# A change to a kernel

A Trainium2 kernel in raw Bass for eight cores. Each change is traced through the code before it is run; then its result is given, and at the end why.

## The inputs

From the reference program:

~~~python
kernel_name = 'mk_adaln_d1_jaxref_1024_9fa5e2'
~~~

The reference program's inputs, by name, type and shape, before any split over the cores:

~~~text
L0_attn_x: float32 [8, 4096, 1024]
L0_attn_ln_gamma: float32 [1024]
L0_attn_ln_beta: float32 [1024]
L0_attn_W_in: float32 [1024, 4096]
L0_attn_b_in: float32 [4096]
L0_attn_conv_w: float32 [4, 2048]
L0_attn_conv_b: float32 [2048]
L0_attn_W_x: float32 [2048, 96]
L0_attn_W_dt: float32 [64, 2048]
L0_attn_b_dt: float32 [2048]
L0_attn_A_log: float32 [2048, 16]
L0_attn_D: float32 [2048]
L0_attn_W_out: float32 [2048, 1024]
L0_attn_b_out: float32 [1024]
L0_ffn_w1: float32 [4096, 1024]
L0_ffn_b1: float32 [4096]
L0_ffn_w2: float32 [1024, 4096]
L0_ffn_b2: float32 [1024]
L0_c: float32 [8, 1024]
L0_wmod: float32 [1024, 6144]
~~~

## The kernel

This version passes the check below. Parts that the changes do not touch are left out, as marked.

~~~python
import contextlib
import numpy as np
import concourse.bass as bass
import concourse.mybir as mybir
from concourse.bass_utils import run_bass_kernel_spmd
from concourse.alu_op_type import AluOpType as OP
F32 = mybir.dt.float32
BF16 = mybir.dt.bfloat16
AF = mybir.ActivationFunctionType
MAGIC = float(3 * 2 ** 22)
L = 4096
DM = 1024
DI = 2048
NS = 16
DTR = 64
HID = 4096
SEC = 512
NSEC = L // SEC
SS = 1024
LENGTH = [512, 1024, 1024, 1024, 512]
NCH = len(LENGTH)
FIRST = [sum(LENGTH[:_c]) // SEC for _c in range(NCH)]
CHUNK = [_c for _c in range(NCH) for _ in range(LENGTH[_c] // SEC)]
BCOL = [512, 0, 0, 0, 0]
G = DI // 128
FT = DM // 128
HT = HID // 128
EPS = 1e-5
PAIR = 2 * FT * 128 + 4 * 128
NU = NCH * G * NS
GU = G * NS
STEPS = {"mod": 0, "in": 108, "rs": 26, "out": 106}
def phase_steps(p):
    if p[0] == "mod":
        return {0: 16, 1: 32}[p[1]]
    return STEPS[p[0]]
PROLOGUE = [("mod", 0), ("in", 0)]
STRETCHES = [(GU - 22, [("in", 1), ("in", 2)]), (22, [("in", 3, 0, 20)]),
             (3 * GU + 10, [("in", 3, 20, 200), ("in", 4), ("mod", 1), ("in", 5), ("rs", 0), ("out", 0), ("in", 6),
                       ("out", 1), ("out", 2), ("in", 7), ("out", 3), ("out", 4)]),
             (GU - 10, [("out", 5), ("out", 6)])]
EPILOGUE = [("out", 7)]
ORDER = list(dict.fromkeys(PROLOGUE + [p[:2] for _n, ps in STRETCHES for p in ps] + EPILOGUE))
BEFORE = {ORDER[i]: ORDER[i - 1] if i else None for i in range(len(ORDER))}
BESIDE = []
for _n, _ps in STRETCHES:
    _all = [(p[:2], i) for p in _ps for i in range(phase_steps(p)) if len(p) == 2 or p[2] <= i < p[3]]
    for _u in range(_n):
        BESIDE.append(_all[len(_all) * _u // _n:len(_all) * (_u + 1) // _n])
FILLS = {"in": "AD" + "AD" + "ADD" * G + "A" + "A" * G,
         "out": "D" * FT + "AD" + "A" * HT + "D" * FT,
         "rs": "A" * FT}
LOADS = {"in": G, "out": FT + 16 + 16, "rs": 16}
F0, W0, LN0 = {}, {}, {}
EMPTIED = ""
_w = _l = 0
for _p in ORDER:
    F0[_p], W0[_p], LN0[_p] = len(EMPTIED), _w, _l
    if _p[0] == "mod":
        EMPTIED += "A" * (16 if _p[1] == 0 else 32)
        _w += 8 if _p[1] == 0 else 16
    else:
        EMPTIED += FILLS[_p[0]]
        _w += LOADS[_p[0]] if _p != ("in", 0) else 0
        _l += {"in": 2, "out": 1, "rs": 0}[_p[0]]
def emptied(f):
    return EMPTIED[:f + 1].count(EMPTIED[f])
EMPTIED_N = [emptied(_f) for _f in range(len(EMPTIED))]
MOD_LOADS = {W0[("mod", _k)] + _j for _k in range(2) for _j in range(8 + 8 * _k)}
LOADED_N = [sum(1 for _v in range(_u % 3, _u + 1, 3) if (_v in MOD_LOADS) == (_u in MOD_LOADS)) for _u in range(_w)]
PIECES = [("w1", j) for j in range(HT)] + [("w2", j) for j in range(HT)]
PIECE_AT = [12 * _k for _k in range(21)]
PIECE_AT += [GU + 5 * _k for _k in range(len(PIECES) + 1 - len(PIECE_AT))]
def piece(u):
    k = sum(1 for v in PIECE_AT if v <= u) - 1
    return k, u - PIECE_AT[k]
def build_program():
    nc = bass.Bass("TRN2", target_bir_lowering=False)
    def din(name, shape):
        return nc.dram_tensor(name, shape, F32, kind="ExternalInput").ap()
    def scratch(name, shape):
        return nc.dram_tensor(name, shape, BF16, kind="Internal").ap()
    xs = din("xs", [NSEC, 128, FT, SEC])
    win = din("win", [128, G * 2048])
    v_taps = din("v_taps", [128, G * 4])
    Wx = din("Wx", [128, G * 128])
    Wdt = din("Wdt", [DTR, DI])
    A_log_t = din("A_log_t", [128, G * NS])
    D_diag = din("D_diag", [128, G * 128])
    W_out = din("W_out", [128, FT * G * 128])
    w1T = din("w1T", [128, HT * FT * 128])
    w2T = din("w2T", [128, FT * HT * 128])
    wmod = din("wmod", [128, 48 * 1024])
# ... lines 94 to 104 left out
    outT = nc.dram_tensor("outT", [DM, L], F32, kind="ExternalOutput").ap()
# ... lines 106 to 113 left out
    PREP_SRC = {"w1": w1T, "w2": w2T}
    PREP_DST = {"w1": w1q_bf, "w2": w2q_bf}
    st = contextlib.ExitStack()
    def sb(name, shape, dtype):
        return st.enter_context(nc.sbuf_tensor(name, shape, dtype))
    def ring(name, n, shape, dtype):
        return [sb(f"{name}{i}", shape, dtype) for i in range(n)]
    c_ones = sb("c_ones", [128, 128], BF16)
    c_eye = sb("c_eye", [128, 128], BF16)
# ... lines 123 to 142 left out
    c_ca1 = sb("c_ca1", [128, FT], F32)
    c_s16cb = sb("c_s16cb", [128, FT], F32)
    c_b16sb = sb("c_b16sb", [128, FT], F32)
    c_eps = sb("c_eps", [128, 1], F32)
# ... lines 147 to 155 left out
    b_modv = sb("b_modv", [128, 48], F32)
# ... lines 157 to 160 left out
    r1f = r1.bitcast(F32)
    r2 = b_u[:, G * SEC:(G + FT) * SEC]
    r3 = b_u[:, (G + FT) * SEC:]
    b_t2 = sb("b_t2", [128, FT * SEC], BF16)
    p_rows = b_t2[0:96, 0:256].bitcast(F32)
    b_x1 = sb("b_x1", [128, FT * SEC], BF16)
    pr_f = b_x1[:, 0:2048].bitcast(F32)
    pr_b = [b_x1[:, 2048 + i * 1024:3072 + i * 1024] for i in range(2)]
    b_m = sb("b_m", [128, SEC], BF16)
    b_v = sb("b_v", [128, SEC], F32)
    b_r = sb("b_r", [128, SEC], BF16)
    b_s = sb("b_s", [128, 7168], BF16)
    r_uraw = [b_s[:, i * 512:(i + 1) * 512] for i in range(2)]
    r_th = [b_s[:, 1024 + i * 1024:2048 + i * 1024].bitcast(F32) for i in range(2)]
    r_sr = [b_s[:, 3072 + i * 512:3584 + i * 512] for i in range(2)]
    r_sp = [b_s[:, i * 1024:(i + 1) * 1024].bitcast(F32) for i in range(3)]
    b_dt = b_s[0:64, 4096:4608]
    b_B = b_s[0:16, 4608:5120]
    b_C = b_s[0:16, 5120:5632]
    r_xt = [b_s[:, i * 1024:(i + 1) * 1024].bitcast(F32) for i in range(3)]
# ... lines 181 to 193 left out
    ps_dA = [st.enter_context(nc.psum_tensor(f"ps_dA{i}", [128, SS], F32)) for i in range(2)]
    ps_y = st.enter_context(nc.psum_tensor("ps_y", [128, SS], F32))
    ps_w = [st.enter_context(nc.psum_tensor(f"ps_w{i}", [128, SEC], F32)) for i in range(2)]
    def sem(name):
        return st.enter_context(nc.semaphore(name))
    s_const = sem("s_const")
    s_cast = sem("s_cast")
# ... lines 201 to 206 left out
    s_pd = sem("s_pd")
# ... lines 208 to 212 left out
    s_fill = sem("s_fill")
    s_evA = sem("s_evA")
    s_evD = sem("s_evD")
    s_half = sem("s_half")
    s_wl = [sem(f"s_wl{i}") for i in range(3)]
    s_wm = [sem(f"s_wm{i}") for i in range(3)]
    s_sq = sem("s_sq")
    s_ln = sem("s_ln")
    s_d = sem("s_d")
    s_z = sem("s_z")
    s_x = sem("s_x")
    s_xb = sem("s_xb")
    s_t2 = sem("s_t2")
    s_t2st = sem("s_t2st")
    s_xn = sem("s_xn")
    s_th = sem("s_th")
    s_srst = [sem(f"s_srst{i}") for i in range(2)]
    s_sust = sem("s_sust")
    s_xd = sem("s_xd")
    s_bcst = sem("s_bcst")
    s_sp = sem("s_sp")
    s_dl = sem("s_dl")
# ... lines 235 to 252 left out
    s_st = sem("s_st")
    s_tmp = sem("s_tmp")
    s_ymm = sem("s_ymm")
    s_yD = sem("s_yD")
    s_yv = sem("s_yv")
    s_yg = sem("s_yg")
    s_ygst = [sem(f"s_ygst{i}") for i in range(2)]
    N_CONST = 11
    N_CAST = 5
    SUMS, PAIRS, XDBL, DTS = 0, 4, 4 + 3 * G, 5 + 3 * G
    OUTS, SUM3, W1S, W2S = 0, FT, FT + 2, FT + 2 + HT
    def wait_empty(eng, f):
        eng.wait_ge(s_evA if EMPTIED[f] == "A" else s_evD, EMPTIED_N[f])
    def wait_used(eng, wl):
        p = [q for q in ORDER if W0[q] <= wl and q != ("in", 0)][-1]
        j = wl - W0[p]
        if p[0] == "mod":
            eng.wait_ge(s_fill, F0[p] + 2 * j + 2)
        elif p[0] == "in":
            eng.wait_ge(s_fill, F0[p] + PAIRS + 3 * j + 3)
        elif p[0] == "rs":
            eng.wait_ge(s_fill, F0[p] + j // 2 + 1)
        elif j < FT:
            eng.wait_ge(s_fill, F0[p] + OUTS + j + 1)
        elif j < FT + 16:
            eng.wait_ge(s_fill, F0[p] + W1S + 2 * (j - FT) + 2)
        elif j % 2 == 0:
            eng.wait_ge(s_half, p[1] * FT + (j - FT - 16) // 2 + 1)
        else:
            eng.wait_ge(s_fill, F0[p] + W2S + (j - FT - 16) // 2 + 1)
    def wait_loaded(eng, wl):
        eng.wait_ge((s_wm if wl in MOD_LOADS else s_wl)[wl % 3], 16 * LOADED_N[wl])
    def wait_r1_free(eng, p):
        b = BEFORE[p]
        while b is not None and b[0] in ("mod", "rs"):
            b = BEFORE[b]
        if b is None:
            return
        if b[0] == "in":
            eng.wait_ge(s_du, 8 * (b[1] + 1))
            eng.wait_ge(s_sust, 64 * (b[1] + 1))
        else:
            eng.wait_ge(s_fill, F0[b] + W2S + FT)
    def in_before(p):
        return sum(1 for q in ORDER[:ORDER.index(p)] if q[0] == "in")
    def out_before(p):
        return sum(1 for q in ORDER[:ORDER.index(p)] if q[0] == "out")
    def sp_program(sp):
        for dst, src in ((c_A, A_log_t), (c_gam, v_gamma), (c_bet, v_beta), (c_biu, v_b_in_u),
                         (c_44b, v_b_dt), (p_bout, v_b_out), (c_b1h, v_b1), (p_b2, v_b2), (p_vc, v_c),
                         (p_rows, v_rows), (c_taps, v_taps)):
            sp.dma_start(out=dst[:], in_=src).then_inc(s_const, 16)
        def load_w(wl, src):
            if wl >= 3:
                wait_used(sp, wl - 3)
            sp.dma_start(out=r_w[wl % 3][:, 0:src.shape[1]], in_=src).then_inc(s_wl[wl % 3], 16)
        def inp(s, i):
            p = ("in", s)
            c = CHUNK[s]
            t0 = (s - FIRST[c]) * SEC
            if i == 0:
                wait_r1_free(sp, p)
                for q in range(4):
                    sp.dma_start(out=r1f[:, q * 1024:(q + 1) * 1024],
                                 in_=xs[s, :, 2 * q:2 * q + 2, :].rearrange("p f t -> p (f t)")).then_inc(s_x, 16)
            if i in (10, 14, 18) or (37 <= i < 76 and (i - 28) % 3 == 0):
                j = (i - 10) // 4 if i < 28 else (i - 28) // 3
                if s == 0:
                    sp.wait_ge(s_win[j], 16)
                    sp.wait_ge(s_tap, j + 1)
                    sp.dma_start(out=win_bf[:, j * PAIR:(j + 1) * PAIR], in_=w_in0[j]).then_inc(s_winst, 16)
                else:
                    if s == 1 and j == 0:
                        sp.wait_ge(s_winst, 16 * G)
                    load_w(W0[p] + j, win_bf[:, j * PAIR:(j + 1) * PAIR])
            if i == 23:
                sp.wait_ge(s_t2, 4 * s + 4)
                sp.dma_start(out=t2_hbm[s], in_=b_t2[:]).then_inc(s_t2st, 16)
            if 38 <= i < 86 and (i - 38) % 3 == 0:
                j = (i - 38) // 3
                sp.wait_ge(s_evD, EMPTIED_N[F0[p] + PAIRS + 3 * j + 1])
                sp.dma_start(out=g_hbm[c][j, :, 3, t0:t0 + SEC], in_=r_sr[j % 2]).then_inc(s_srst[j % 2], 16)
            if 48 <= i < 86 and (i - 48) % 12 == 0:
                j = (i - 48) // 12
                sp.wait_ge(s_evD, EMPTIED_N[F0[p] + PAIRS + 3 * (4 * j + 3) + 2])
                sp.dma_start(out=g_hbm[c][4 * j:4 * j + 4, :, 2, t0:t0 + SEC].rearrange("g p t -> p g t"),
                             in_=r1[:, 4 * j * SEC:(4 * j + 4) * SEC].rearrange("p (g t) -> p g t", t=SEC)
# ... lines 340 to 351 left out
            if 93 <= i < 108 and i % 2 == 1:
# ... lines 353 to 355 left out
                sp.dma_start(out=g_hbm[c][2 * k:2 * k + 2, :, 1, t0:t0 + SEC].rearrange("g p t -> p g t"),
                             in_=r3[:, o:o + 2 * SEC].rearrange("p (g t) -> p g t", t=SEC)
                             ).then_inc(s_dust[k % 2], 16)
        def rs(i):
            if i < 16:
                if i == 0:
                    for k in range(2):
                        sp.wait_ge(s_pst[k], 16 * len(PIECES) // 2)
                load_w(W0[("rs", 0)] + i, w2q_bf[:, i * 2048:(i + 1) * 2048])
        def outp(s, i):
            p = ("out", s)
            if i == 0:
# ... lines 368 to 370 left out
                for k in range(2):
                    sp.wait_ge(s_ygst[k], 16 * (G // 2) * (CHUNK[s] + 1))
                sp.wait_ge(s_t2st, 16 * in_before(p))
                for q in range(4):
                    sp.dma_start(out=r1[:, q * 2048:(q + 1) * 2048],
                                 in_=yg_hbm[s, :, 4 * q:4 * q + 4, :].rearrange("p g t -> p (g t)")
                                 ).then_inc(s_ygl, 16)
                sp.dma_start(out=b_t2[:], in_=t2_hbm[s]).then_inc(s_ygl, 16)
            if i < 16 and i % 2 == 0:
                load_w(W0[p] + i // 2, wout_bf[:, (i // 2) * 2048:(i // 2 + 1) * 2048])
            if i in (1, 2, 3) or (7 <= i < 16 and i % 2 == 1):
                m = i - 1 if i < 4 else (i - 1) // 2
                k = FT * s + m
                if m == 0:
                    sp.wait_ge(s_dl, G * in_before(p))
                if k >= 3:
                    wait_empty(sp, F0[p] + m - 3 if m >= 3 else F0[("out", s - 1)] + FT + m - 3)
                sp.dma_start(out=r_xt[k % 3], in_=xs[s, :, m, :]).then_inc(s_xt[k % 3], 16)
            if i in (22, 24, 26) or (39 <= i < 65 and i % 2 == 1):
                j = (i - 22) // 2 if i < 30 else (i - 33) // 2
# ... lines 391 to 402 left out
        def bg(p, i):
            if p[0] == "in":
                inp(p[1], i)
            elif p[0] == "out":
                outp(p[1], i)
            elif p[0] == "rs":
                rs(i)
        def load_BC(dst, row, c, q, t0, t1, done):
            sp.dma_start(out=dst[:, 2 * q * SS:(2 * q + 2) * SS].rearrange("p (n t) -> p n t", t=SS)
                         [:, :, BCOL[c] + t0:BCOL[c] + t1],
                         in_=bc_hbm[c][row:row + 1, 2 * q:2 * q + 2, t0:t1].broadcast_to((128, 2, t1 - t0))
                         ).then_inc(done[q], 16)
        def load_B(c, q):
            if c >= 1:
                sp.wait_ge(s_bt, (c - 1) * GU + (G - 1) * NS + 2 * q + 2)
            load_BC(b_B16, 0, c, q, SEC if c == 1 else 0, LENGTH[c], s_B)
        def load_C(c, q):
            if c >= 1:
                sp.wait_ge(s_tmp, (c - 1) * GU + (G - 1) * NS + 2 * q + 2)
            load_BC(b_C16, 1, c, q, SEC if c == 1 else 0, LENGTH[c], s_C)
# ... lines 423 to 485 left out
        for i in range(2):
            sp.wait_ge(s_ost[i], 16 * 4 * NSEC)
    def act_program(act):
        act.wait_ge(s_const, 16 * (N_CONST))
        act.activation(p_t[0][:], p_vc[:], AF.Tanh, scale=0.5).then_inc(s_aexp, 1)
        act.activation(st_h[:], c_A[:], AF.Exp).then_inc(s_aexp, 1)
        def mean(f, ln):
            act.wait_ge(s_fill, f + 1)
            act.activation(b_m[:], ps_w[f % 2][:], AF.Identity, scale=1.0 / DM)
            act.activation(b_v[:], ps_w[f % 2][:], AF.Square, scale=1.0 / DM).then_inc(s_evA, 1)
        def log_var(f, ln):
            act.wait_ge(s_evD, EMPTIED_N[f + 1])
            act.activation(b_v[:], b_v[:], AF.Ln, bias=c_eps[:]).then_inc(s_ln, 1)
        def rstd(ln):
            act.wait_ge(s_ln, 2 * ln + 1)
            act.activation(b_r[:], b_v[:], AF.Exp, scale=-0.5).then_inc(s_ln, 1)
        def mod(part, i):
            p = ("mod", part)
            n = 8 if part == 0 else 16
            if 7 <= i < 7 + n:
                for k in range(2):
                    m = 2 * (i - 7) + k
                    f = F0[p] + m
                    act.wait_ge(s_fill, f + 1)
                    act.activation(b_modv[:, 16 * part + m:16 * part + m + 1], ps_w[f % 2][:, 0:1], AF.Identity,
                                   scale=0.5).then_inc(s_evA, 1)
        def inp(s, i):
            p = ("in", s)
            f0 = F0[p]
            ln = LN0[p]
            if 3 <= i < 11:
                q, kind = divmod(i - 3, 2)
                src = r1f[:, q * 1024:(q + 1) * 1024]
                if kind == 0:
                    act.wait_ge(s_x, 64 * (s + 1))
                    act.activation(r2[:, q * 1024:(q + 1) * 1024], src, AF.Identity).then_inc(s_xb, 1)
                else:
                    if q == 0 and in_before(p) >= 1:
                        for k in range(2):
                            act.wait_ge(s_dlst[k], 16 * 4 * in_before(p))
                            act.wait_ge(s_dust[k], 16 * 4 * in_before(p))
                    act.activation(r3[:, q * 1024:(q + 1) * 1024], src, AF.Square).then_inc(s_sq, 1)
            if i == 11:
                mean(f0 + SUMS, ln)
            if i == 13:
                log_var(f0 + SUMS, ln)
            if i == 14:
                rstd(ln)
            if 16 <= i < 24:
                q, kind = divmod(i - 16, 2)
                if kind == 0:
                    act.wait_ge(s_z, 2 * ln + 1 + q // 2)
                    if q == 0:
                        if in_before(p) >= 1:
                            act.wait_ge(s_t2st, 16 * in_before(p))
                        if s == 0:
                            act.wait_ge(s_pd, 10)
                    for ft in (2 * q, 2 * q + 1):
                        a = act.activation(b_t2[:, ft * SEC:(ft + 1) * SEC], r2[:, ft * SEC:(ft + 1) * SEC],
                                           AF.Identity, scale=c_ca1[:, ft:ft + 1], bias=b_modv[:, ft:ft + 1])
                    a.then_inc(s_t2, 1)
                else:
                    act.wait_ge(s_t2, 4 * s + q + 1)
                    act.activation(r3[:, q * 1024:(q + 1) * 1024], b_t2[:, q * 1024:(q + 1) * 1024],
                                   AF.Square).then_inc(s_sq, 1)
            if i == 25:
                mean(f0 + SUMS + 2, ln + 1)
            if i == 27:
                log_var(f0 + SUMS + 2, ln + 1)
            if i == 28:
                rstd(ln + 1)
            if 30 <= i < 34:
                q = i - 30
                act.wait_ge(s_z, 2 * ln + 3 + q // 2)
                for ft in (2 * q, 2 * q + 1):
                    t = r2[:, ft * SEC:(ft + 1) * SEC]
                    a = act.activation(t, t, AF.Identity, scale=c_gam[:, ft:ft + 1], bias=c_bet[:, ft:ft + 1])
                a.then_inc(s_xn, 1)
            if 35 <= i < 83 and (i - 35) % 3 == 0:
                j = (i - 35) // 3
                f = f0 + PAIRS + 3 * j
                act.wait_ge(s_fill, f + 1)
                act.activation(st_halo[s % 2][:, 3 * j:3 * j + 3], ps_w[f % 2][:, SEC - 3:SEC], AF.Identity,
                               bias=c_biu[:, j:j + 1])
                act.activation(r_uraw[j % 2], ps_w[f % 2][:], AF.Identity, bias=c_biu[:, j:j + 1]).then_inc(s_evA, 1)
            if 36 <= i < 84 and (i - 36) % 3 < 2:
                j, kind = divmod(i - 36, 3)
                f = f0 + PAIRS + 3 * j + 1 + kind
                act.wait_ge(s_fill, f + 1)
                k = 2 * (G * s + j) + kind
                if k >= 2:
                    act.wait_ge(s_evD, EMPTIED_N[f - 3] if j >= 1 else EMPTIED_N[f0 + SUMS + 3])
                act.activation(r_th[kind], ps_w[f % 2][:], AF.Tanh, scale=0.5).then_inc(s_th, 1)
            if i == 86:
                f = f0 + XDBL
                act.wait_ge(s_fill, f + 1)
                if in_before(p) >= 1:
                    act.wait_ge(s_bcst, 32 * in_before(p))
                if out_before(p) >= 1:
                    for k in range(2):
                        act.wait_ge(s_ost[k], 16 * 4 * out_before(p))
                act.activation(b_B, ps_w[f % 2][64:80, :], AF.Identity, scale=0.5)
                act.activation(b_C, ps_w[f % 2][96:112, :], AF.Identity, scale=0.5).then_inc(s_xd, 1)
                act.activation(b_dt, ps_w[f % 2][0:64, :], AF.Identity, scale=0.5).then_inc(s_evA, 1)
            if 88 <= i < 106:
                k = i - 90
                if 0 <= k < G:
# ... lines 593 to 596 left out
                    o = (k // 2 % 2 * 2 + k % 2) * SEC
                    act.activation(r3[:, o:o + SEC], r_sp[k % 3], AF.Ln, bias=c_one[:]).then_inc(s_dl, 1)
                k = i - 89
                if 0 <= k < G:
                    act.wait_ge(s_evA, EMPTIED_N[f0 + DTS + k])
                    act.activation(r_sp[k % 3], r_sp[k % 3], AF.Exp, scale=-1.0, bias=c_44[:]).then_inc(s_sp, 1)
                k = i - 88
                if 0 <= k < G:
                    f = f0 + DTS + k
                    act.wait_ge(s_fill, f + 1)
                    if k == 0:
                        act.wait_ge(s_evD, EMPTIED_N[f0 + PAIRS + 3 * G - 1])
                    act.activation(r_sp[k % 3], ps_w[f % 2][:], AF.Relu, scale=-1.0, bias=c_44b[:, k:k + 1]
                                   ).then_inc(s_evA, 1)
        def rs(i):
            if i >= 6 and i % 2 == 0 and i < 22:
                m = (i - 6) // 2
                f = F0[("rs", 0)] + m
                act.wait_ge(s_fill, f + 1)
                act.activation(c_rs[:, m:m + 1], ps_w[f % 2][:, 0:1], AF.Identity).then_inc(s_evA, 1)
        def outp(s, i):
            p = ("out", s)
            f0 = F0[p]
            ln = LN0[p]
            if 5 <= i < 21 and i % 2 == 1:
                m = (i - 5) // 2
                k = FT * s + m
                act.wait_ge(s_xt[k % 3], 16 * (k // 3 + 1))
                act.activation(r_xt[k % 3], r_xt[k % 3], AF.Identity, bias=c_gabo[:, m:m + 1]).then_inc(s_xc, 1)
            if 9 <= i < 22 and (i - 9) % 4 == 0:
                q = (i - 9) // 4
                act.wait_ge(s_evD, EMPTIED_N[f0 + 2 * q + 1])
                if q == 0:
                    for k in range(2):
                        act.wait_ge(s_dlst[k], 16 * 4 * in_before(p))
                        act.wait_ge(s_dust[k], 16 * 4 * in_before(p))
                act.activation(r3[:, q * 1024:(q + 1) * 1024], b_x1[:, q * 1024:(q + 1) * 1024],
                               AF.Square).then_inc(s_sq, 1)
            if i == 22:
                mean(f0 + SUM3, ln)
# ... lines 637 to 672 left out
        def bg(p, i):
            if p[0] == "in":
                inp(p[1], i)
            elif p[0] == "out":
                outp(p[1], i)
            elif p[0] == "rs":
                rs(i)
            else:
                mod(p[1], i)
        def decay(u):
            j, n = divmod(u, NS)
            g = j % G
            if n == 0:
                act.wait_ge(s_g[j % 2], 16 * (j // 2 + 1))
            if u >= 2:
                act.wait_ge(s_scan, u - 1)
            t = LENGTH[j // G]
            act.activation(ps_dA[u % 2][:, 0:t], r_g[j % 2][:, 0:t], AF.Exp, scale=c_A[:, g * NS + n:g * NS + n + 1]
                           ).then_inc(s_dA, 1)
# ... lines 692 to 695 left out
        for u in range(NU + 8):
# ... lines 697 to 709 left out
            if k < len(PIECES):
# ... lines 711 to 713 left out
                if r == 4:
                    act.wait_ge(s_pv, k + 1)
                    if k >= 2:
                        act.wait_ge(s_pst[k % 2], 16 * (k // 2))
                    act.activation(pr_b[k % 2], pr_f, AF.Identity, bias=c_nmagic[:]).then_inc(s_pc, 1)
        for p in EPILOGUE:
            for i in range(phase_steps(p)):
                bg(p, i)
    def dve_program(dve):
# ... lines 723 to 729 left out
        dve.wait_ge(s_aexp, 2)
        dve.scalar_tensor_tensor(p_t[1][:], p_t[0][:], 1.0, p_vc[:], op0=OP.add, op1=OP.mult).then_inc(s_pd, 1)
        dve.wait_ge(s_pd, 1)
        dve.tensor_copy(p_scbf[:], p_t[1][:]).then_inc(s_pd, 1)
        dve.tensor_scalar(c_A[:], st_h[:], -1.0, None, op0=OP.mult).then_inc(s_cset, 1)
        dve.wait_ge(s_cset, 1)
        dve.memset(st_h[:], 0.0)
        dve.tensor_scalar(c_44b[:], c_44b[:], -1.0, 44.0, op0=OP.mult, op1=OP.add)
        dve.tensor_copy(c_rows[:], p_rows[:]).then_inc(s_pd, 1)
        dve.wait_ge(s_pd, 3)
        dve.tensor_tensor(p_rows[0:64, :], p_rows[0:64, :], c_rows[0:64, :], OP.subtract).then_inc(s_pd, 1)
        dve.wait_ge(s_pd, 4)
        dve.tensor_copy(c_rows[0:64, :], p_rows[0:64, :]).then_inc(s_pd, 1)
        dve.wait_ge(s_pd, 5)
        dve.tensor_tensor(p_rows[0:32, :], p_rows[0:32, :], c_rows[0:32, :], OP.subtract).then_inc(s_pd, 1)
        dve.wait_ge(s_pd, 6)
        dve.tensor_copy(c_rows[0:32, :], p_rows[0:32, :]).then_inc(s_pd, 1)
        dve.wait_ge(s_cast, 16 * N_CAST)
        dve.tensor_scalar(c_eye4[:], c_eye[:], 4.0, None, op0=OP.mult).then_inc(s_cset, 1)
        for j in range(G):
            for k in range(4):
# ... lines 751 to 753 left out
        def quant_bias(b, first):
            dve.tensor_scalar(b[:], b[:], 64.0, MAGIC, op0=OP.mult, op1=OP.add).then_inc(s_pd, 1)
            dve.wait_ge(s_pd, first + 1)
            dve.tensor_scalar(b[:], b[:], MAGIC - 128.0, MAGIC + 127.0, op0=OP.max, op1=OP.min).then_inc(s_pd, 1)
            dve.wait_ge(s_pd, first + 2)
        def var(f):
            dve.wait_ge(s_evA, EMPTIED_N[f])
            dve.wait_ge(s_fill, f + 2)
            dve.scalar_tensor_tensor(b_v[:], ps_w[(f + 1) % 2][:], 1.0 / DM, b_v[:], op0=OP.mult, op1=OP.subtract
                                     ).then_inc(s_evD, 1)
        def diff(src, half):
            o = half * 4 * SEC
            dve.tensor_tensor(r2[:, o:o + 4 * SEC].rearrange("p (f t) -> p f t", t=SEC),
                              src[:, o:o + 4 * SEC].rearrange("p (f t) -> p f t", t=SEC),
                              b_m[:].unsqueeze(1).broadcast_to((128, 4, SEC)), OP.subtract).then_inc(s_d, 1)
        def norm(ln, half):
            o = half * 4 * SEC
            dve.wait_ge(s_ln, 2 * ln + 2)
            dve.wait_ge(s_d, 2 * ln + 1 + half)
            t = r2[:, o:o + 4 * SEC].rearrange("p (f t) -> p f t", t=SEC)
            dve.tensor_tensor(t, t, b_r[:].unsqueeze(1).broadcast_to((128, 4, SEC)), OP.mult).then_inc(s_z, 1)
        def inp(s, i):
            p = ("in", s)
            f0 = F0[p]
            ln = LN0[p]
            if s == 0 and i == 2:
                wait_empty(dve, F0[("mod", 0)] + 15)
                dve.tensor_scalar(c_ca1[:], b_modv[:, FT:2 * FT], 1.0, None, op0=OP.add).then_inc(s_pd, 1)
                quant_bias(c_b1h, 8)
            if i == 12:
                var(f0 + SUMS)
            if i in (12, 13):
                diff(r1f, i - 12)
            if i in (15, 16):
                norm(ln, i - 15)
            if i == 26:
                var(f0 + SUMS + 2)
            if i in (26, 27):
                diff(b_t2, i - 26)
            if i in (29, 30):
                norm(ln + 1, i - 29)
            if 37 <= i < 85 and (i - 37) % 3 < 2:
                j, kind = divmod(i - 37, 3)
                f = f0 + PAIRS + 3 * j + 1 + kind
                dve.wait_ge(s_th, 2 * (G * s + j) + kind + 1)
                k = G * s + j
                if kind == 0:
                    if k >= 2:
                        dve.wait_ge(s_srst[j % 2], 16 * (k // 2))
                    dst = r_sr[j % 2]
                else:
                    dst = r1[:, j * SEC:(j + 1) * SEC]
                dve.scalar_tensor_tensor(dst, r_th[kind], 1.0, ps_w[f % 2][:], op0=OP.add, op1=OP.mult
                                         ).then_inc(s_evD, 1)
            if 92 <= i < 108 and i % 2 == 0:
                k = (i - 92) // 2
# ... lines 810 to 813 left out
                dve.tensor_tensor(r3[:, 4 * SEC + o:4 * SEC + o + 2 * SEC], r3[:, o:o + 2 * SEC],
                                  r1[:, 2 * k * SEC:(2 * k + 2) * SEC], OP.mult).then_inc(s_du, 1)
        PD1 = 10
        def gate(dst, col, first):
            src = b_modv[:, col:col + FT]
            dve.tensor_scalar(p_t[2][:], src, -1.0, None, op0=OP.mult).then_inc(s_pd, 1)
            dve.wait_ge(s_pd, first + 1)
            dve.tensor_tensor(p_t[3][:], p_t[2][:], src, OP.max).then_inc(s_pd, 1)
            dve.wait_ge(s_pd, first + 2)
            dve.tensor_scalar(p_t[4][:], p_t[3][:], 0.25, None, op0=OP.max).then_inc(s_pd, 1)
            dve.tensor_scalar(p_t[5][:], src, 0.0, None, op0=OP.is_ge).then_inc(s_pd, 1)
            dve.wait_ge(s_pd, first + 4)
            dve.tensor_scalar(p_t[3][:], p_t[5][:], 2.0, -1.0, op0=OP.mult, op1=OP.add).then_inc(s_pd, 1)
            dve.wait_ge(s_pd, first + 5)
            dve.tensor_tensor(dst[:], p_t[4][:], p_t[3][:], OP.mult).then_inc(s_pd, 1)
            dve.wait_ge(s_pd, first + 6)
        def mod(part, i):
# ... lines 831 to 833 left out
            if i == 25:
                wait_empty(dve, F0[p] + 31)
                dve.tensor_scalar(c_b1h[:], c_b1h[:], MAGIC, 0.25, op0=OP.subtract, op1=OP.mult).then_inc(s_pd, 1)
                dve.wait_ge(s_pd, PD1 + 1)
                dve.tensor_scalar(c_b1h[:], c_b1h[:], 128.0, None, op0=OP.add)
# ... lines 839 to 843 left out
            if i == 27:
# ... lines 845 to 848 left out
                dve.tensor_scalar(c_b2q[:], p_b2[:], MAGIC, 1.0 / 64.0, op0=OP.subtract, op1=OP.mult
                                  ).then_inc(s_pd, 1)
        def rs(i):
            if i == 22:
                wait_empty(dve, F0[("rs", 0)] + FT - 1)
                dve.wait_ge(s_pd, PD1 + 16)
                dve.scalar_tensor_tensor(p_t[1][:], c_rs[:], -0.125, c_b2q[:], op0=OP.mult, op1=OP.add
                                         ).then_inc(s_pd, 1)
                dve.wait_ge(s_pd, PD1 + 17)
                dve.tensor_tensor(c_x1b[:], p_t[1][:], c_gb[:], OP.mult).then_inc(s_pd, 1)
        def outp(s, i):
            p = ("out", s)
# ... lines 861 to 897 left out
        def bg(p, i):
            if p[0] == "in":
                inp(p[1], i)
            elif p[0] == "out":
                outp(p[1], i)
            elif p[0] == "rs":
                rs(i)
            else:
                mod(p[1], i)
# ... lines 907 to 923 left out
        for u in range(NU + 8):
# ... lines 925 to 933 left out
            if n == 4 and j >= 1:
                dve.wait_ge(s_yv, j)
                t = LENGTH[(j - 1) // G]
                dve.tensor_tensor(r_yg[(j - 1) % 2][:, 0:t], r_yg[(j - 1) % 2][:, 0:t],
                                  r_g[(j - 1) % 2][:, 3 * t:4 * t], OP.mult).then_inc(s_yg, 1)
            if u + 1 < NU:
                inject(u + 1)
            if u < NU:
# ... lines 942 to 951 left out
                dve.tensor_tensor_scan(r_h[u % 3][:, 0:t], ps_dA[u % 2][:, 0:t], r_bt[u % 3][:, 0:t], st_h[:, col:col + 1],
                                       op0=OP.mult, op1=OP.add).then_inc(s_scan, 1)
        for p in EPILOGUE:
            for i in range(phase_steps(p)):
                bg(p, i)
    def pe_program(pe):
        def open_bank(f):
            if f >= 2:
                wait_empty(pe, f - 2)
            return ps_w[f % 2]
        def mod(part, i):
            p = ("mod", part)
            n = 8 if part == 0 else 16
            if 6 <= i < 6 + n:
# ... lines 966 to 969 left out
                for k in range(2):
                    f = F0[p] + 2 * (i - 6) + k
                    bank = open_bank(f)
                    for t in range(FT):
                        mm = pe.matmul(bank[:, 0:1], r_w[wl % 3][:, (8 * k + t) * 128:(8 * k + t + 1) * 128],
                                       p_scbf[:, t:t + 1], start=(t == 0), stop=(t == FT - 1))
                    mm.then_inc(s_fill, 1)
        def total(bank, src, q):
            for ft in (2 * q, 2 * q + 1):
                mm = pe.matmul(bank[:], c_ones[:], src[:, ft * SEC:(ft + 1) * SEC],
                               start=(ft == 0), stop=(ft == FT - 1))
            if q == 3:
                mm.then_inc(s_fill, 1)
        def inp(s, i):
            p = ("in", s)
            f0 = F0[p]
            ln = LN0[p]
            if 4 <= i < 12:
                q, kind = divmod(i - 4, 2)
                f = f0 + SUMS + kind
                bank = open_bank(f) if q == 0 else ps_w[f % 2]
                if kind == 0:
                    pe.wait_ge(s_xb, 4 * s + q + 1)
                    total(bank, r2, q)
                else:
                    pe.wait_ge(s_sq, 4 * ln + q + 1)
                    total(bank, r3, q)
            if 17 <= i < 25:
                q, kind = divmod(i - 17, 2)
                f = f0 + SUMS + 2 + kind
                bank = open_bank(f) if q == 0 else ps_w[f % 2]
                if kind == 0:
                    pe.wait_ge(s_t2, 4 * s + q + 1)
                    total(bank, b_t2, q)
                else:
                    pe.wait_ge(s_sq, 4 * ln + 4 + q + 1)
                    total(bank, r3, q)
            if 34 <= i < 82:
                j, kind = divmod(i - 34, 3)
                f = f0 + PAIRS + 3 * j + kind
                wl = W0[p] + j
                w = w_in0[j] if s == 0 else r_w[wl % 3]
                if j == 0 and kind == 0:
                    if s == 0:
                        pe.wait_ge(s_cast, 16 * N_CAST)
                        pe.wait_ge(s_cset, 2)
                    pe.wait_ge(s_xn, 4 * s + 4)
# ... lines 1017 to 1032 left out
                else:
# ... lines 1034 to 1043 left out
                    mm = pe.matmul(bank[:], w[:, 2048 + 384:2560], r_uraw[j % 2], start=False, stop=True)
                mm.then_inc(s_fill, 1)
            if i in (84, 85):
                f = f0 + XDBL
                if i == 84:
                    bank = open_bank(f)
                    pe.wait_ge(s_evD, EMPTIED_N[f - 1])
                for k in range((i - 84) * 8, (i - 84) * 8 + 8):
                    mm = pe.matmul(ps_w[f % 2][:], c_Wx[:, k * 128:(k + 1) * 128], r1[:, k * SEC:(k + 1) * SEC],
                                   start=(k == 0), stop=(k == G - 1))
                if i == 85:
                    mm.then_inc(s_fill, 1)
            if 87 <= i < 103:
                k = i - 87
                f = f0 + DTS + k
                bank = open_bank(f)
                if k == 0:
                    wait_empty(pe, f0 + XDBL)
                pe.matmul(bank[:], c_Wdt[:, k * 128:(k + 1) * 128], b_dt, start=True, stop=True).then_inc(s_fill, 1)
        def rs(i):
            if 4 <= i < 20:
                q = i - 4
# ... lines 1066 to 1136 left out
        def bg(p, i):
            if p[0] == "in":
                inp(p[1], i)
            elif p[0] == "out":
                outp(p[1], i)
            elif p[0] == "rs":
                rs(i)
            else:
                mod(p[1], i)
# ... lines 1146 to 1175 left out
        def load_mod(j, wl):
            if wl >= 3:
                wait_used(pool, wl - 3)
            pool.dma_start(out=r_w[wl % 3][:, 0:2048], in_=wmod[:, j * 2048:(j + 1) * 2048]
                           ).then_inc(s_wm[wl % 3], 16)
        for dst, src in ((c_eye, eye), (c_sel, v_sel), (c_Wx, Wx), (c_Wdt, Wdt), (c_Dd, D_diag)):
# ... lines 1182 to 1218 left out
def _vec_tiles(v, ntiles):
    return np.ascontiguousarray(v.reshape(ntiles, 128).T.astype(np.float32))
_prog_cache = {}
def _get_prog():
    if "nc" not in _prog_cache:
        _prog_cache["nc"] = build_program()
    return _prog_cache["nc"]
def make_inputs(args):
# ... lines 1227 to 1229 left out
    def tiles(W):
        K, M = W.shape
        return W.astype(f32).reshape(K // 128, 128, M // 128, 128).transpose(1, 2, 0, 3)
    def diagonals(v):
        n = v.size // 128
        d = np.zeros((128, n, 128), f32)
        r = np.arange(128)
        for i in range(n):
            d[r, i, r] = v[i * 128:(i + 1) * 128]
        return d
# ... lines 1240 to 1251 left out
    shared = {
# ... lines 1253 to 1260 left out
        "v_sel": np.ascontiguousarray(np.tile(np.eye(32, dtype=f32), (3, 1))),
        "v_rows": np.ascontiguousarray(np.tile(rows, (3, 1))),
        "v_gamma": _vec_tiles(ln_g, FT), "v_beta": _vec_tiles(ln_b, FT),
        "v_b_in_u": _vec_tiles(b_in[0:DI], G),
        "v_b_dt": _vec_tiles(b_dt, G),
        "v_b_out": _vec_tiles(b_out, FT), "v_b1": _vec_tiles(b1, HT),
        "v_b2": _vec_tiles(b2, FT),
    }
    in_maps = []
    for b in range(8):
        m = dict(shared)
        m["xs"] = np.ascontiguousarray(
            x[b].T.astype(f32).reshape(FT, 128, NSEC, SEC).transpose(2, 1, 0, 3))
        m["v_c"] = _vec_tiles(c[b], FT)
        in_maps.append(m)
    return in_maps
def kernel(L0_attn_x, L0_attn_ln_gamma, L0_attn_ln_beta, L0_attn_W_in,
           L0_attn_b_in, L0_attn_conv_w, L0_attn_conv_b, L0_attn_W_x,
           L0_attn_W_dt, L0_attn_b_dt, L0_attn_A_log, L0_attn_D,
           L0_attn_W_out, L0_attn_b_out, L0_ffn_w1, L0_ffn_b1, L0_ffn_w2,
           L0_ffn_b2, L0_c, L0_wmod):
    args = (np.asarray(L0_attn_x), np.asarray(L0_attn_ln_gamma),
            np.asarray(L0_attn_ln_beta), np.asarray(L0_attn_W_in),
# ... lines 1284 to 1297 left out
~~~

## The check

Each version is built for the chip and then run in the instruction-level simulator with its race detector on. The run must end, and the outputs must be finite and agree with the reference within bounds. A version can fail by a data race, a semaphore race, a deadlock, NaN or inf, wrong values, a read of memory that it has not written, or a refusal by the build. The simulator fills memory that was never written with NaN and refuses most reads of bytes that still belong to an earlier tile.

## Change 1, to the kernel above

~~~diff
--- before.py
+++ after.py
@@ -47,7 +47,7 @@
     _all = [(p[:2], i) for p in _ps for i in range(phase_steps(p)) if len(p) == 2 or p[2] <= i < p[3]]
     for _u in range(_n):
         BESIDE.append(_all[len(_all) * _u // _n:len(_all) * (_u + 1) // _n])
-FILLS = {"in": "AD" + "AD" + "ADD" * G + "A" + "A" * G,
+FILLS = {"in": "A" * FT + "AD" + "ADD" * G + "A" + "A" * G,
          "out": "D" * FT + "AD" + "A" * HT + "D" * FT,
          "rs": "A" * FT}
 LOADS = {"in": G, "out": FT + 16 + 16, "rs": 16}
@@ -62,7 +62,7 @@
     else:
         EMPTIED += FILLS[_p[0]]
         _w += LOADS[_p[0]] if _p != ("in", 0) else 0
-        _l += {"in": 2, "out": 1, "rs": 0}[_p[0]]
+        _l += {"in": 1, "out": 1, "rs": 0}[_p[0]]
 def emptied(f):
     return EMPTIED[:f + 1].count(EMPTIED[f])
 EMPTIED_N = [emptied(_f) for _f in range(len(EMPTIED))]
@@ -81,6 +81,7 @@
     def scratch(name, shape):
         return nc.dram_tensor(name, shape, BF16, kind="Internal").ap()
     xs = din("xs", [NSEC, 128, FT, SEC])
+    xtok = din("xtok", [NSEC, 4, 128, DM])
     win = din("win", [128, G * 2048])
     v_taps = din("v_taps", [128, G * 4])
     Wx = din("Wx", [128, G * 128])
@@ -168,6 +169,7 @@
     pr_b = [b_x1[:, 2048 + i * 1024:3072 + i * 1024] for i in range(2)]
     b_m = sb("b_m", [128, SEC], BF16)
     b_v = sb("b_v", [128, SEC], F32)
+    t_sum, t_mean, t_var, t_r, t_nb = b_v[:, 0:8], b_v[:, 8:16], b_v[:, 16:20], b_v[:, 20:24], b_v[:, 24:28]
     b_r = sb("b_r", [128, SEC], BF16)
     b_s = sb("b_s", [128, 7168], BF16)
     r_uraw = [b_s[:, i * 512:(i + 1) * 512] for i in range(2)]
@@ -222,7 +224,11 @@
     s_z = sem("s_z")
     s_x = sem("s_x")
     s_xb = sem("s_xb")
-    s_t2 = sem("s_t2")
+    s_tv = sem("s_tv")
+    s_tq = sem("s_tq")
+    s_tr = sem("s_tr")
+    s_tn = sem("s_tn")
+    s_zt = sem("s_zt")
     s_t2st = sem("s_t2st")
     s_xn = sem("s_xn")
     s_th = sem("s_th")
@@ -259,7 +265,8 @@
     s_ygst = [sem(f"s_ygst{i}") for i in range(2)]
     N_CONST = 11
     N_CAST = 5
-    SUMS, PAIRS, XDBL, DTS = 0, 4, 4 + 3 * G, 5 + 3 * G
+    ZT, SUMS, PAIRS = 0, FT, FT + 2
+    XDBL, DTS = PAIRS + 3 * G, PAIRS + 3 * G + 1
     OUTS, SUM3, W1S, W2S = 0, FT, FT + 2, FT + 2 + HT
     def wait_empty(eng, f):
         eng.wait_ge(s_evA if EMPTIED[f] == "A" else s_evD, EMPTIED_N[f])
@@ -314,7 +321,7 @@
                 wait_r1_free(sp, p)
                 for q in range(4):
                     sp.dma_start(out=r1f[:, q * 1024:(q + 1) * 1024],
-                                 in_=xs[s, :, 2 * q:2 * q + 2, :].rearrange("p f t -> p (f t)")).then_inc(s_x, 16)
+                                 in_=xtok[s, q]).then_inc(s_x, 16)
             if i in (10, 14, 18) or (37 <= i < 76 and (i - 28) % 3 == 0):
                 j = (i - 10) // 4 if i < 28 else (i - 28) // 3
                 if s == 0:
@@ -326,7 +333,7 @@
                         sp.wait_ge(s_winst, 16 * G)
                     load_w(W0[p] + j, win_bf[:, j * PAIR:(j + 1) * PAIR])
             if i == 23:
-                sp.wait_ge(s_t2, 4 * s + 4)
+                sp.wait_ge(s_evA, EMPTIED_N[F0[p] + ZT + FT - 1])
                 sp.dma_start(out=t2_hbm[s], in_=b_t2[:]).then_inc(s_t2st, 16)
             if 38 <= i < 86 and (i - 38) % 3 == 0:
                 j = (i - 38) // 3
@@ -516,47 +523,57 @@
             if 3 <= i < 11:
                 q, kind = divmod(i - 3, 2)
                 src = r1f[:, q * 1024:(q + 1) * 1024]
-                if kind == 0:
+                if i == 3:
                     act.wait_ge(s_x, 64 * (s + 1))
-                    act.activation(r2[:, q * 1024:(q + 1) * 1024], src, AF.Identity).then_inc(s_xb, 1)
-                else:
-                    if q == 0 and in_before(p) >= 1:
+                    if in_before(p) >= 1:
                         for k in range(2):
                             act.wait_ge(s_dlst[k], 16 * 4 * in_before(p))
                             act.wait_ge(s_dust[k], 16 * 4 * in_before(p))
-                    act.activation(r3[:, q * 1024:(q + 1) * 1024], src, AF.Square).then_inc(s_sq, 1)
-            if i == 11:
+                    act.wait_ge(s_ln, 2 * ln)
+                if kind == 0:
+                    act.activation(r2[:, q * 1024:(q + 1) * 1024], src, AF.Identity,
+                                   accum_out=t_sum[:, q:q + 1]).then_inc(s_xb, 1)
+                else:
+                    act.activation(r3[:, q * 1024:(q + 1) * 1024], src, AF.Square,
+                                   accum_out=t_sum[:, 4 + q:5 + q]).then_inc(s_xb, 1)
+            if i == 13:
+                act.wait_ge(s_tv, 2 * s + 2)
+                act.activation(t_var, t_var, AF.Ln, bias=c_eps[:]).then_inc(s_tr, 1)
+                act.wait_ge(s_tr, 2 * s + 1)
+                act.activation(t_r, t_var, AF.Exp, scale=-0.5).then_inc(s_tr, 1)
+            if i in (15, 16):
+                act.wait_ge(s_tn, s + 1)
+                act.wait_ge(s_xb, 8 * (s + 1))
+                for q in (2 * (i - 15), 2 * (i - 15) + 1):
+                    act.activation(r2[:, q * 1024:(q + 1) * 1024], r1f[:, q * 1024:(q + 1) * 1024], AF.Identity,
+                                   scale=t_r[:, q:q + 1], bias=t_nb[:, q:q + 1]).then_inc(s_zt, 1)
+            if 18 <= i < 22:
+                q = i - 18
+                if q == 0:
+                    if in_before(p) >= 1:
+                        act.wait_ge(s_t2st, 16 * in_before(p))
+                    if s == 0:
+                        act.wait_ge(s_pd, 10)
+                for ft in (2 * q, 2 * q + 1):
+                    f = f0 + ZT + ft
+                    act.wait_ge(s_fill, f + 1)
+                    act.activation(b_t2[:, ft * SEC:(ft + 1) * SEC], ps_w[f % 2][:],
+                                   AF.Identity, scale=c_ca1[:, ft:ft + 1], bias=b_modv[:, ft:ft + 1]
+                                   ).then_inc(s_evA, 1)
+            if 20 <= i < 24:
+                q = i - 20
+                act.wait_ge(s_evA, EMPTIED_N[f0 + ZT + 2 * q + 1])
+                act.activation(r3[:, q * 1024:(q + 1) * 1024], b_t2[:, q * 1024:(q + 1) * 1024],
+                               AF.Square).then_inc(s_sq, 1)
+            if i == 25:
                 mean(f0 + SUMS, ln)
-            if i == 13:
+            if i == 27:
                 log_var(f0 + SUMS, ln)
-            if i == 14:
+            if i == 28:
                 rstd(ln)
-            if 16 <= i < 24:
-                q, kind = divmod(i - 16, 2)
-                if kind == 0:
-                    act.wait_ge(s_z, 2 * ln + 1 + q // 2)
-                    if q == 0:
-                        if in_before(p) >= 1:
-                            act.wait_ge(s_t2st, 16 * in_before(p))
-                        if s == 0:
-                            act.wait_ge(s_pd, 10)
-                    for ft in (2 * q, 2 * q + 1):
-                        a = act.activation(b_t2[:, ft * SEC:(ft + 1) * SEC], r2[:, ft * SEC:(ft + 1) * SEC],
-                                           AF.Identity, scale=c_ca1[:, ft:ft + 1], bias=b_modv[:, ft:ft + 1])
-                    a.then_inc(s_t2, 1)
-                else:
-                    act.wait_ge(s_t2, 4 * s + q + 1)
-                    act.activation(r3[:, q * 1024:(q + 1) * 1024], b_t2[:, q * 1024:(q + 1) * 1024],
-                                   AF.Square).then_inc(s_sq, 1)
-            if i == 25:
-                mean(f0 + SUMS + 2, ln + 1)
-            if i == 27:
-                log_var(f0 + SUMS + 2, ln + 1)
-            if i == 28:
-                rstd(ln + 1)
             if 30 <= i < 34:
                 q = i - 30
-                act.wait_ge(s_z, 2 * ln + 3 + q // 2)
+                act.wait_ge(s_z, 2 * ln + 1 + q // 2)
                 for ft in (2 * q, 2 * q + 1):
                     t = r2[:, ft * SEC:(ft + 1) * SEC]
                     a = act.activation(t, t, AF.Identity, scale=c_gam[:, ft:ft + 1], bias=c_bet[:, ft:ft + 1])
@@ -574,7 +591,7 @@
                 act.wait_ge(s_fill, f + 1)
                 k = 2 * (G * s + j) + kind
                 if k >= 2:
-                    act.wait_ge(s_evD, EMPTIED_N[f - 3] if j >= 1 else EMPTIED_N[f0 + SUMS + 3])
+                    act.wait_ge(s_evD, EMPTIED_N[f - 3] if j >= 1 else EMPTIED_N[f0 + SUMS + 1])
                 act.activation(r_th[kind], ps_w[f % 2][:], AF.Tanh, scale=0.5).then_inc(s_th, 1)
             if i == 86:
                 f = f0 + XDBL
@@ -780,18 +797,26 @@
                 wait_empty(dve, F0[("mod", 0)] + 15)
                 dve.tensor_scalar(c_ca1[:], b_modv[:, FT:2 * FT], 1.0, None, op0=OP.add).then_inc(s_pd, 1)
                 quant_bias(c_b1h, 8)
-            if i == 12:
+            if i == 11:
+                dve.wait_ge(s_xb, 8 * (s + 1))
+                dve.tensor_scalar(t_mean, t_sum, 1.0 / DM, None, op0=OP.mult).then_inc(s_tv, 1)
+                dve.wait_ge(s_tv, 2 * s + 1)
+                if s >= 1:
+                    dve.wait_ge(s_zt, 4 * s)
+                dve.tensor_tensor(t_nb, t_mean[:, 0:4], t_mean[:, 0:4], OP.mult).then_inc(s_tq, 1)
+                dve.wait_ge(s_tq, s + 1)
+                dve.tensor_tensor(t_var, t_mean[:, 4:8], t_nb, OP.subtract).then_inc(s_tv, 1)
+            if i == 13:
+                dve.wait_ge(s_tr, 2 * s + 2)
+                dve.wait_ge(s_tv, 2 * s + 2)
+                dve.scalar_tensor_tensor(t_nb, t_mean[:, 0:4], -1.0, t_r, op0=OP.mult, op1=OP.mult
+                                         ).then_inc(s_tn, 1)
+            if i == 26:
                 var(f0 + SUMS)
-            if i in (12, 13):
-                diff(r1f, i - 12)
-            if i in (15, 16):
-                norm(ln, i - 15)
-            if i == 26:
-                var(f0 + SUMS + 2)
             if i in (26, 27):
                 diff(b_t2, i - 26)
             if i in (29, 30):
-                norm(ln + 1, i - 29)
+                norm(ln, i - 29)
             if 37 <= i < 85 and (i - 37) % 3 < 2:
                 j, kind = divmod(i - 37, 3)
                 f = f0 + PAIRS + 3 * j + 1 + kind
@@ -984,26 +1009,28 @@
             p = ("in", s)
             f0 = F0[p]
             ln = LN0[p]
-            if 4 <= i < 12:
-                q, kind = divmod(i - 4, 2)
-                f = f0 + SUMS + kind
-                bank = open_bank(f) if q == 0 else ps_w[f % 2]
-                if kind == 0:
-                    pe.wait_ge(s_xb, 4 * s + q + 1)
-                    total(bank, r2, q)
-                else:
-                    pe.wait_ge(s_sq, 4 * ln + q + 1)
-                    total(bank, r3, q)
-            if 17 <= i < 25:
-                q, kind = divmod(i - 17, 2)
-                f = f0 + SUMS + 2 + kind
-                bank = open_bank(f) if q == 0 else ps_w[f % 2]
-                if kind == 0:
-                    pe.wait_ge(s_t2, 4 * s + q + 1)
-                    total(bank, b_t2, q)
-                else:
-                    pe.wait_ge(s_sq, 4 * ln + 4 + q + 1)
-                    total(bank, r3, q)
+            if 17 <= i < 21:
+                if i == 17:
+                    pe.wait_ge(s_zt, 4 * (s + 1))
+                    pe.wait_ge(s_cast, 16 * N_CAST)
+                for ft in (2 * (i - 17), 2 * (i - 17) + 1):
+                    f = f0 + ZT + ft
+                    bank = open_bank(f)
+                    for b in range(4):
+                        mm = pe.matmul(bank[:, b * 128:(b + 1) * 128],
+                                       r2[:, b * 1024 + ft * 128:b * 1024 + (ft + 1) * 128], c_eye[:],
+                                       start=True, stop=True)
+                    mm.then_inc(s_fill, 1)
+            if i in (22, 24):
+                f = f0 + SUMS + (i - 22) // 2
+                bank = open_bank(f)
+                for q in range(4):
+                    if i == 22:
+                        pe.wait_ge(s_evA, EMPTIED_N[f0 + ZT + 2 * q + 1])
+                        total(bank, b_t2, q)
+                    else:
+                        pe.wait_ge(s_sq, 4 * ln + q + 1)
+                        total(bank, r3, q)
             if 34 <= i < 82:
                 j, kind = divmod(i - 34, 3)
                 f = f0 + PAIRS + 3 * j + kind
@@ -1271,6 +1298,7 @@
         m = dict(shared)
         m["xs"] = np.ascontiguousarray(
             x[b].T.astype(f32).reshape(FT, 128, NSEC, SEC).transpose(2, 1, 0, 3))
+        m["xtok"] = np.ascontiguousarray(x[b].astype(f32).reshape(NSEC, 4, 128, DM))
         m["v_c"] = _vec_tiles(c[b], FT)
         in_maps.append(m)
     return in_maps
~~~

### Trace

1. The hunks in diff order.
 - `FILLS["in"]` becomes eight `A`, then `AD`, with the rest as before. `_l` grows by 1 per in phase.
 - A new input `xtok` [NSEC, 4, 128, DM] is declared.
 - `t_sum, t_mean, t_var, t_r, t_nb` are views of `b_v` columns 0 to 27.
 - `s_t2` goes; `s_tv, s_tq, s_tr, s_tn, s_zt` come.
 - ZT=0, SUMS=8, PAIRS=10, and XDBL and DTS are derived from them.
 - SP loads `xtok[s, q]` into `r1f`, and the `b_t2` store waits on `s_evA`.
 - ACT: accumulated sums into `t_sum`, Ln/Exp on `t_var`, normalise into `r2`, evacuate the transposes into `b_t2`, squares, one LN instead of two.
 - The `r_th` wait uses SUMS+1.
 - DVE: small statistics at i = 11 and 13; the first var/diff/norm is removed.
 - PE: 32 identity matmuls into `ps_w`, then the two sums at i = 22 and 24.
 - Host: `xtok` is filled.

2. Fill numbering. The length is 8+2+48+1+16 = 75; XDBL = 58 and DTS = 59, so 59+16 = 75. For in 0, f0 = 16. ACT increments `s_evA` once per ZT fill (eight) and once in `mean`; DVE increments `s_evD` once in `var(f0 + SUMS)` for fill 9. That matches `AAAAAAAAAD`. `wait_used` goes through PAIRS and follows. `EMPTIED_N[f0 + SUMS + 1]` is index 9, a `D`, so its `s_evD` wait is the right one.

3. Layouts. `x[b]` reshaped to (8, 4, 128, 1024) gives `xtok[s, q]` as 128 tokens by 1024 features, and `r1f` has 4096 fp32 columns, four blocks of 1024. The matmul computes lhsT.T @ rhs: lhsT is `r2[:, b*1024+ft*128 : +128]` (tokens by features), rhs is `c_eye`, so the result is features by tokens at `bank[:, b*128:(b+1)*128]`. Token b*128+p lands in column b*128+p, matching the old feature-major `b_t2`. For ft=7, b=3 the columns are 3968 to 4095, the last of `r2`.

4. Do four `start=True` matmuls in one bank destroy each other? The Trainium skill's PSUM page says the flag clears the bits of the whole bank but leaves data, and that four transposes packed so are fine because nothing accumulates. Each matmul overwrites its own 128 columns, and ACT reads after `s_fill`. Closed. Operands are bf16 and output fp32.

5. `c_eye` before first use: PE waits `s_cast, 16 * N_CAST` = 80, and the pool loop lists five tensors, `c_eye` among them. The increments themselves are in left-out lines, but the existing pair matmul wait uses the same count. Closed.

6. The overlay on `b_v`. Could ACT write `t_sum` while an earlier LN still reads `b_v`? `act.wait_ge(s_ln, 2 * ln)` precedes the first accumulation. Each earlier LN gives two increments, the second from `rstd`, the last reader of `b_v`. With one LN per in phase and one per out, 2*ln is exact; at in 0 it is zero. DVE's `var` write precedes Ln through `s_evD`. DVE writes `t_mean` only after `s_xb` 8(s+1), later still. In the other direction, `mean` overwrites `b_v` at i = 25 after `s_fill` of SUMS. PE reaches that fill only after `s_zt` 4(s+1), hence after the last reads of `t_r` and `t_nb`, and after DVE's `s_tn`. Closed.

7. The statistics chain for s=0, then s=7.
 - DVE waits `s_xb` 8 (64), scales into `t_mean` and gives `s_tv` 1 (15). It waits for that value, squares the mean into `t_nb` and gives `s_tq` 1 (8), then waits and subtracts into `t_var`, giving `s_tv` 2 (16).
 - ACT waits `s_tv` 2 (16), takes Ln, `s_tr` 1 (15), waits, takes Exp, `s_tr` 2 (16).
 - DVE waits `s_tr` 2 and `s_tv` 2 and writes `t_nb` = -mean*r, `s_tn` 1 (8).
 The `t_nb` rewrite follows its reader through `s_tv`. The VectorE page warns that a same-engine read-after-write needs a semaphore; every such step here has one. ACT's later read of `t_r` as scale is covered by `s_tn`, which follows `s_tr`. `s_zt` 4*s on DVE guards the previous section's `t_nb` readers. Each semaphore has a single incrementing engine. Mean and variance use 1/DM over 1024 columns of one token: right.

8. `accum_out` writes fp32 [128, 1] columns of `t_sum`. The ScalarE page gives ACTIVATE an accumulator output that sums fp32 results along the free dimension. Does it start anew per instruction? The Trainium skill does not say in detail; each instruction has its own column, and no line presets any. This remains a small risk. Ln's `c_eps` is set in left-out lines; the new read follows DVE work through `s_tv`, as the former read followed it through `s_evD`.

9. `r2` and `r3` reuse. ACT's scratch writes at i = 3 to 10 follow `s_x`, which follows `wait_r1_free`, and the `s_dlst`/`s_dust` waits are now before both. The second `r2` write at i = 15 waits `s_xb` 8(s+1), so it is ordered after the scratch copy. PE reads after `s_zt`. DVE's `diff(b_t2, ...)` overwrites `r2` at i = 26: `var` first waits for the evacuation and fill of SUMS, which come after all ZT matmuls on PE. The squares at i = 20 to 23 overwrite `r3` scratch that no other engine reads, and ACT's own wait for `s_xb` 8(s+1) at i = 15 orders them after the scratch squares. Closed.

10. `b_t2`. Old readers include the HBM store (`s_t2st` wait kept), DVE's earlier reads (through `s_tn`, `s_zt`, `s_fill`), PE's earlier sums (before the fills on PE). `p_rows` shares bytes with it, and `s_pd` 10 is kept for s=0, which also covers `c_ca1`. New readers: the squares wait `EMPTIED_N[f0 + ZT + 2q + 1]`, PE's sum the same, SP's store fill 7, and `diff` comes after SUMS. The removed `s_t2` waits are all replaced in the printed lines.

11. Does the step order deadlock? PE i=17 fills ZT 0 and 1; PE i=18 needs both emptied by ACT i=18, which needs PE i=17. PE i=20 needs fills 4 and 5 emptied by ACT i=20, which needs PE i=19. PE i=22 needs ZT 7 from ACT i=21; PE i=24 needs `s_sq` up to ACT i=23. ACT i=25 needs PE i=22. DVE i=11 needs ACT i=10, ACT i=13 needs DVE i=11, DVE i=13 needs ACT i=13, ACT i=15 needs DVE i=13. No arrow points to a later step.
 Same-step waits among scan units: `decay(u)` needs the scan of u-2, and the long stretch already runs up to two steps per unit, so neighbouring steps of engines already meet inside one unit. Nothing visible closes a cycle, though parts of the loops are left out. The split of ("in", 3) at step 20 keeps the same order on every engine.

12. LN counts. `s_sq`: four per LN, waits 4*ln+q+1. `s_d` and `s_z`: two per LN, and ACT waits 2*ln+1+q//2. For in 1, ln=1: `s_z` 3 and 4. The last `mean`/`var` pair uses banks 0 and 1 by parity; 75 against 69 changes the total by an even number.

13. Weighing. No fault was followed to a failure. The riskiest access is the `t_sum` write into `b_v`, closed by `act.wait_ge(s_ln, 2 * ln)` before it and by the `s_zt` to `s_fill` chain after it. The residue is unseen lines and the accumulator's start. The forecast is a pass.

Verdict before the run: it passes the check (chance of passing: 80 in 100).

### Result

The version passed the check. It also gave the right result on a Trainium2 chip.

## Why change 1 passed

A near version deadlocked:

~~~text
DeadlockException: Deadlock detected!
simulate(): machine quiescent with 5 timeline(s) still parked — deadlock:
  Core 0: SP is stuck at I-70 (EventSemaphore, just before kernel.py:338): s_t2 (Sem151) is 0 and must be >= 4. Nothing found on this core adds to it.
  Core 0: PL is stuck at I-37068 (EventSemaphore, just before kernel.py:1235): s_C0 (Sem189) is 0 and must be >= 16. SP I-197 (DMACopy, kernel.py:419) would add 16, but comes 127 instructions after I-70, where SP is stuck; 5 more instructions would add to it.
[cut]
~~~

From that version to this one:

~~~diff
--- before.py
+++ after.py
@@ -230,5 +230,4 @@
     s_tn = sem("s_tn")
     s_zt = sem("s_zt")
-    s_t2 = sem("s_t2")
     s_t2st = sem("s_t2st")
     s_xn = sem("s_xn")
@@ -335,5 +334,5 @@
                     load_w(W0[p] + j, win_bf[:, j * PAIR:(j + 1) * PAIR])
             if i == 23:
-                sp.wait_ge(s_t2, 4 * s + 4)
+                sp.wait_ge(s_evA, EMPTIED_N[F0[p] + ZT + FT - 1])
                 sp.dma_start(out=t2_hbm[s], in_=b_t2[:]).then_inc(s_t2st, 16)
             if 38 <= i < 86 and (i - 38) % 3 == 0:
~~~

The change deletes both `a.then_inc(s_t2, 1)` and the block around it, so every wait on `s_t2` had to move to a count that is still raised. The easiest one to miss is on another engine: SP's store of `b_t2` at `if i == 23:`. In this version it reads `sp.wait_ge(s_evA, EMPTIED_N[F0[p] + ZT + FT - 1])`. For section 0 that is fill 16 + 0 + 7 = 23. Its count is 24: 16 from `("mod", 0)` and 8 from the transposes, whose evacuations write `b_t2` and end in `.then_inc(s_evA, 1)`.

The near version kept `sp.wait_ge(s_t2, 4 * s + 4)`. Its message names exactly that: SP at I-70, `s_t2` 0, needed 4, "Nothing found on this core adds to it". SP issues in order, so its I-197, 127 instructions later, never runs, and Pool's wait on `s_C0` starves behind it. The rule comes from the message and the code: a wait needs an increment that still exists.

Another large risk is the overlay of `t_sum` on `b_v`. `act.wait_ge(s_ln, 2 * ln)` holds back the first accumulation until the previous `rstd` has read `b_v`. No run shows that wait removed.

The trace in hindsight. The forecast was right. Step 10 decided it: it listed SP's store among the readers of `b_t2` and found that the removed `s_t2` waits "are all replaced". Steps 6 and 11 closed the other two large risks, the `b_v` overlay and the step order. Step 8 left open whether the accumulator output starts anew in each ACTIVATE; the right result in the simulator and on the chip settles that for this use. Steps 5, 8 and 11 rested partly on left-out lines (the `s_cast` increments, the setting of `c_eps`, parts of the unit loops); the pass shows no fault there.

To carry over. When a change removes the instructions that increment a semaphore, search every engine's program, the DMA stores included, for waits on it, and recount the replacement value from the new fill order.
